# Two-layer cross-attention written as raw engine programs: unit pipeline, bf16 three-way split for scores, max shift through extra contraction rows, and 1.58-bit weights in layer 1

A Trainium2 kernel in raw Bass, reviewed for correctness before it was run.

## The reference

~~~python
import numpy as np
import jax
import jax.numpy as jnp
def _softmax(x, axis=-1):
    return jax.nn.softmax(x, axis=axis)
def _gelu(x):
    return jax.nn.gelu(x, approximate=True)
def _silu(x):
    return jax.nn.silu(x)
def _sigmoid(x):
    return jax.nn.sigmoid(x)
def _layernorm(x, axis=-1, eps=1e-05):
    m = jnp.mean(x, axis=axis, keepdims=True)
    v = jnp.var(x, axis=axis, keepdims=True)
    return (x - m) / jnp.sqrt(v + eps)
def _scatter_add(tgt, idx, src, axis=0):
    return tgt.at[idx].add(src)
def _segment_sum(src, seg, n):
    return jax.ops.segment_sum(src, seg, n)
kernel_name = 'mk_xattn_seq_d2_seqx_r4_41b850'
def setup_inputs(seed: int=0):
    np.random.seed(seed)
    _w = jnp.asarray
    def _rec_inputs():
        import jax
        import jax.numpy as jnp
        _rk = jax.random.key(seed)
        x = -0.0002928 + 1 * jax.random.normal(jax.random.fold_in(_rk, 1), (8, 512, 256), jnp.float32)
        _lenS = 512 - jax.random.randint(jax.random.fold_in(_rk, 7), (8,), 0, max(1, 512 // 4) + 1, jnp.int32)
        _lenS2 = 1024 - jax.random.randint(jax.random.fold_in(_rk, 8), (8,), 0, max(1, 1024 // 4) + 1, jnp.int32)
        _ctx_1024P = jax.random.normal(jax.random.fold_in(_rk, 11), (8, 16, 256), jnp.float32)
        _ctx_1024c = jax.random.dirichlet(jax.random.fold_in(_rk, 511), 0.3 * jnp.ones((16,), jnp.float32), (8, 1024))
        _ctx_1024t = jnp.einsum('bsk,bkd->bsd', _ctx_1024c, _ctx_1024P)
        _ctx_1024t = _ctx_1024t * jax.lax.rsqrt(jnp.mean(jnp.square(_ctx_1024t)) + 1e-12) * 0.953939
        ctx_1024 = -1.39393e-06 + 0.999914 * (_ctx_1024t + 0.3 * jax.random.normal(jax.random.fold_in(_rk, 611), (8, 1024, 256), jnp.float32))
        return (x, ctx_1024)
    x, ctx_1024 = _rec_inputs()
    def _L0_xattn_setup():
        import jax, jax.numpy as jnp
        import numpy as np
        D_MODEL = 256
        N_HEADS = 16
        D_K = D_MODEL // N_HEADS
        LN_EPS = 1e-05
        def _attention(query, key_value, W_qkv, b_qkv, W_o, b_o, ln_gamma, ln_beta):
            B, Sq, _ = query.shape
            Skv = key_value.shape[1]
            Wq, Wk, Wv = (W_qkv[:D_MODEL], W_qkv[D_MODEL:2 * D_MODEL], W_qkv[2 * D_MODEL:])
            bq, bk, bv = (b_qkv[:D_MODEL], b_qkv[D_MODEL:2 * D_MODEL], b_qkv[2 * D_MODEL:])
            Q = (query @ Wq.T + bq).reshape(B, Sq, N_HEADS, D_K).transpose(0, 2, 1, 3)
            K = (key_value @ Wk.T + bk).reshape(B, Skv, N_HEADS, D_K).transpose(0, 2, 1, 3)
            V = (key_value @ Wv.T + bv).reshape(B, Skv, N_HEADS, D_K).transpose(0, 2, 1, 3)
            scores = jnp.einsum('bhqd,bhkd->bhqk', Q.astype(jnp.float32), K.astype(jnp.float32))
            scores = scores / np.sqrt(D_K)
            attn = jax.nn.softmax(scores, axis=-1)
            context = jnp.einsum('bhqk,bhkd->bhqd', attn, V.astype(jnp.float32)).astype(query.dtype)
            context = context.transpose(0, 2, 1, 3).reshape(B, Sq, D_MODEL)
            output = context @ W_o.T + b_o
            x = output + query
            mu = jnp.mean(x, axis=-1, keepdims=True)
            var = jnp.mean(jnp.square(x - mu), axis=-1, keepdims=True)
            return (x - mu) / jnp.sqrt(var + LN_EPS) * ln_gamma + ln_beta
        key = jax.random.key(seed)
        ks = jax.random.split(key, 8)
        B, Sq, Skv = (2, 512, 512)
        scale = 1.0 / np.sqrt(D_MODEL)
        return {'query': jax.random.normal(ks[0], (B, Sq, D_MODEL), dtype=jnp.float32), 'key_value': jax.random.normal(ks[1], (B, Skv, D_MODEL), dtype=jnp.float32), 'W_qkv': jax.random.normal(ks[2], (3 * D_MODEL, D_MODEL), dtype=jnp.float32) * scale, 'b_qkv': jax.random.normal(ks[3], (3 * D_MODEL,), dtype=jnp.float32) * 0.01, 'W_o': jax.random.normal(ks[4], (D_MODEL, D_MODEL), dtype=jnp.float32) * scale, 'b_o': jax.random.normal(ks[5], (D_MODEL,), dtype=jnp.float32) * 0.01, 'ln_gamma': jnp.ones((D_MODEL,), dtype=jnp.float32), 'ln_beta': jnp.zeros((D_MODEL,), dtype=jnp.float32)}
    _L0_xattn_all = _L0_xattn_setup()
    _L0_xattn_in = {k: v for k, v in _L0_xattn_all.items() if k in ('W_qkv', 'b_qkv', 'W_o', 'b_o', 'ln_gamma', 'ln_beta')}
    del _L0_xattn_all
    def _L1_xattn_setup():
        import jax, jax.numpy as jnp
        import numpy as np
        D_MODEL = 256
        NUM_HEADS = 16
        HEAD_DIM = D_MODEL // NUM_HEADS
        SCALE = HEAD_DIM ** (-0.5)
        LN_EPS = 1e-05
        Q_EPS = 1e-05
        def bit_quant(W):
            gamma = jnp.mean(jnp.abs(W))
            Wq = jnp.clip(jnp.round(W / (gamma + Q_EPS)), -1.0, 1.0) * gamma
            return W + jax.lax.stop_gradient(Wq - W)
        def layer_norm(x, gamma, beta):
            mu = jnp.mean(x, axis=-1, keepdims=True)
            var = jnp.mean(jnp.square(x - mu), axis=-1, keepdims=True)
            return (x - mu) * jax.lax.rsqrt(var + LN_EPS) * gamma + beta
        key = jax.random.key(seed)
        ks = jax.random.split(key, 8)
        B, T, T_ctx, C = (4, 256, 512, D_MODEL)
        w_std = C ** (-0.5)
        return {'x': jax.random.normal(ks[0], (B, T, C), jnp.float32), 'context': jax.random.normal(ks[1], (B, T_ctx, C), jnp.float32), 'Wq': jax.random.normal(ks[2], (C, C), jnp.float32) * w_std, 'bq': jnp.zeros((C,), jnp.float32), 'Wk': jax.random.normal(ks[3], (C, C), jnp.float32) * w_std, 'bk': jnp.zeros((C,), jnp.float32), 'Wv': jax.random.normal(ks[4], (C, C), jnp.float32) * w_std, 'bv': jnp.zeros((C,), jnp.float32), 'Wo': jax.random.normal(ks[5], (C, C), jnp.float32) * w_std, 'bo': jnp.zeros((C,), jnp.float32), 'ln_gamma': jnp.ones((C,), jnp.float32), 'ln_beta': jnp.zeros((C,), jnp.float32)}
    _L1_xattn_all = _L1_xattn_setup()
    _L1_xattn_in = {k: v for k, v in _L1_xattn_all.items() if k in ('Wq', 'bq', 'Wk', 'bk', 'Wv', 'bv', 'Wo', 'bo', 'ln_gamma', 'ln_beta')}
    del _L1_xattn_all
    return {'x': x, 'ctx_1024': ctx_1024, 'L0_xattn_W_qkv': _L0_xattn_in['W_qkv'], 'L0_xattn_b_qkv': _L0_xattn_in['b_qkv'], 'L0_xattn_W_o': _L0_xattn_in['W_o'], 'L0_xattn_b_o': _L0_xattn_in['b_o'], 'L0_xattn_ln_gamma': _L0_xattn_in['ln_gamma'], 'L0_xattn_ln_beta': _L0_xattn_in['ln_beta'], 'L1_xattn_Wq': _L1_xattn_in['Wq'], 'L1_xattn_bq': _L1_xattn_in['bq'], 'L1_xattn_Wk': _L1_xattn_in['Wk'], 'L1_xattn_bk': _L1_xattn_in['bk'], 'L1_xattn_Wv': _L1_xattn_in['Wv'], 'L1_xattn_bv': _L1_xattn_in['bv'], 'L1_xattn_Wo': _L1_xattn_in['Wo'], 'L1_xattn_bo': _L1_xattn_in['bo'], 'L1_xattn_ln_gamma': _L1_xattn_in['ln_gamma'], 'L1_xattn_ln_beta': _L1_xattn_in['ln_beta']}
def reference(x, ctx_1024, L0_xattn_W_qkv, L0_xattn_b_qkv, L0_xattn_W_o, L0_xattn_b_o, L0_xattn_ln_gamma, L0_xattn_ln_beta, L1_xattn_Wq, L1_xattn_bq, L1_xattn_Wk, L1_xattn_bk, L1_xattn_Wv, L1_xattn_bv, L1_xattn_Wo, L1_xattn_bo, L1_xattn_ln_gamma, L1_xattn_ln_beta):
    import jax
    import jax.numpy as jnp
    def _L0_xattn_ref(query, key_value, W_qkv, b_qkv, W_o, b_o, ln_gamma, ln_beta):
        import jax, jax.numpy as jnp
        import numpy as np
        D_MODEL = 256
        N_HEADS = 16
        D_K = D_MODEL // N_HEADS
        LN_EPS = 1e-05
        def _attention(query, key_value, W_qkv, b_qkv, W_o, b_o, ln_gamma, ln_beta):
            B, Sq, _ = query.shape
            Skv = key_value.shape[1]
            Wq, Wk, Wv = (W_qkv[:D_MODEL], W_qkv[D_MODEL:2 * D_MODEL], W_qkv[2 * D_MODEL:])
            bq, bk, bv = (b_qkv[:D_MODEL], b_qkv[D_MODEL:2 * D_MODEL], b_qkv[2 * D_MODEL:])
            Q = (query @ Wq.T + bq).reshape(B, Sq, N_HEADS, D_K).transpose(0, 2, 1, 3)
            K = (key_value @ Wk.T + bk).reshape(B, Skv, N_HEADS, D_K).transpose(0, 2, 1, 3)
            V = (key_value @ Wv.T + bv).reshape(B, Skv, N_HEADS, D_K).transpose(0, 2, 1, 3)
            scores = jnp.einsum('bhqd,bhkd->bhqk', Q.astype(jnp.float32), K.astype(jnp.float32))
            scores = scores / np.sqrt(D_K)
            attn = jax.nn.softmax(scores, axis=-1)
            context = jnp.einsum('bhqk,bhkd->bhqd', attn, V.astype(jnp.float32)).astype(query.dtype)
            context = context.transpose(0, 2, 1, 3).reshape(B, Sq, D_MODEL)
            output = context @ W_o.T + b_o
            x = output + query
            mu = jnp.mean(x, axis=-1, keepdims=True)
            var = jnp.mean(jnp.square(x - mu), axis=-1, keepdims=True)
            return (x - mu) / jnp.sqrt(var + LN_EPS) * ln_gamma + ln_beta
        return _attention(query, key_value, W_qkv, b_qkv, W_o, b_o, ln_gamma, ln_beta)
    def _L1_xattn_ref(x, context, Wq, bq, Wk, bk, Wv, bv, Wo, bo, ln_gamma, ln_beta):
        import jax, jax.numpy as jnp
        import numpy as np
        D_MODEL = 256
        NUM_HEADS = 16
        HEAD_DIM = D_MODEL // NUM_HEADS
        SCALE = HEAD_DIM ** (-0.5)
        LN_EPS = 1e-05
        Q_EPS = 1e-05
        def bit_quant(W):
            gamma = jnp.mean(jnp.abs(W))
            Wq = jnp.clip(jnp.round(W / (gamma + Q_EPS)), -1.0, 1.0) * gamma
            return W + jax.lax.stop_gradient(Wq - W)
        def layer_norm(x, gamma, beta):
            mu = jnp.mean(x, axis=-1, keepdims=True)
            var = jnp.mean(jnp.square(x - mu), axis=-1, keepdims=True)
            return (x - mu) * jax.lax.rsqrt(var + LN_EPS) * gamma + beta
        B, T, C = x.shape
        T_ctx = context.shape[1]
        residual = x
        xn = layer_norm(x, ln_gamma, ln_beta)
        q = xn @ bit_quant(Wq).T + bq
        k = context @ bit_quant(Wk).T + bk
        v = context @ bit_quant(Wv).T + bv
        q = q.reshape(B, T, NUM_HEADS, HEAD_DIM)
        k = k.reshape(B, T_ctx, NUM_HEADS, HEAD_DIM)
        v = v.reshape(B, T_ctx, NUM_HEADS, HEAD_DIM)
        scores = jnp.einsum('bqhd,bkhd->bhqk', q, k) * SCALE
        probs = jax.nn.softmax(scores, axis=-1)
        out = jnp.einsum('bhqk,bkhd->bqhd', probs, v).reshape(B, T, C)
        return residual + (out @ bit_quant(Wo).T + bo)
    x = _L0_xattn_ref(x, ctx_1024, L0_xattn_W_qkv, L0_xattn_b_qkv, L0_xattn_W_o, L0_xattn_b_o, L0_xattn_ln_gamma, L0_xattn_ln_beta)
    x = _L1_xattn_ref(x, ctx_1024, L1_xattn_Wq, L1_xattn_bq, L1_xattn_Wk, L1_xattn_bk, L1_xattn_Wv, L1_xattn_bv, L1_xattn_Wo, L1_xattn_bo, L1_xattn_ln_gamma, L1_xattn_ln_beta)
    return x
_drawn_inputs = setup_inputs
def setup_inputs(seed=0):
    import zlib
    import numpy as np
    out = dict(_drawn_inputs(seed))
    spreads = {'L0_xattn_ln_gamma': (1.0, 0.2),
     'L0_xattn_ln_beta': (0.0, 0.1),
     'L1_xattn_bq': (0.0, 0.8),
     'L1_xattn_bk': (0.0, 0.8),
     'L1_xattn_bv': (0.0, 0.1),
     'L1_xattn_bo': (0.0, 0.1),
     'L1_xattn_ln_gamma': (1.0, 0.6),
     'L1_xattn_ln_beta': (0.0, 0.8)}
    factors = {'L0_xattn_b_qkv': 6.668, 'L0_xattn_b_o': 6.335}
    for name, (base, spread) in spreads.items():
        noise = np.random.default_rng([zlib.crc32(name.encode()), seed]).standard_normal(out[name].shape)
        drawn = base * np.exp(spread * noise) if base else spread * noise
        out[name] = jnp.asarray(drawn.astype(out[name].dtype))
    for name, factor in factors.items():
        out[name] = (out[name] * factor).astype(out[name].dtype)
    return out
~~~

## The kernel

A first version; none has passed the check yet.

The kernel runs sixteen (layer, batch) units as one software pipeline over five engine programs, with a runtime loop over the six middle batches of each layer. Scores use 96 bf16 contraction rows, six products of three-way split Q and K, for near-fp32 accuracy. Two further rows add the negated row maximum, so the exponential needs only a scale. Projections, V placement and row maxima for the next group or unit, and the output projection of the previous unit, fill in around the score and PV steps.

~~~python
from contextlib import ExitStack
import concourse.bass as bass
from concourse import mybir
ALU = mybir.AluOpType
ACT = mybir.ActivationFunctionType
AX = mybir.AxisListType
F32 = mybir.dt.float32
BF16 = mybir.dt.bfloat16
P = 128
B, SQ, SK, D, H = 8, 512, 1024, 256, 16
DH = D // H
GH = 4
NG = H // GH
QB = SQ // P
KB = SK // P
NC = D // P
BANK = 512
KH = SK // BANK
K_PART = (0, 1, 2, 0, 1, 0)
Q_PART = (0, 0, 0, 1, 1, 2)
NT = len(K_PART)
ROWS = NT * DH
SROWS = ROWS + 2
LN_EPS = 1e-5
QUANT_EPS = 1e-5
SCALE = float(DH) ** -0.5
HALF_TILES = KH + 1
TILES = NC * HALF_TILES
NEXT_MAX = (6, 6, 5, 5, 5, 5, 0, 0)
Q, K, V, O = range(4)
def prep_items(layer):
    rows = [("xnT", c) for c in range(NC)] if layer == 1 else []
    return (rows + [("k", 0, 0), ("k", 0, 1), ("q", 0), ("v", 0)],
            [("v", 1), ("v", 2)],
            [("k", 1, 0), ("k", 1, 1), ("q", 1), ("v", 3)],
            [])
def max_items(g):
    return [("max", g, h, qb, kh) for h in range(GH) for qb in range(QB) for kh in range(KH)]
class Unit:
    def __init__(self, index, layer, batch, w0, parity, before, after):
        self.index, self.layer, self.batch = index, layer, batch
        self.w0, self.parity, self.before, self.after = w0, parity, before, after
        self.plan = {}
        for g in range(NG):
            todo = max_items((g + 1) % NG) if g + 1 < NG or after is not None else []
            late = [("maxT", (g + 1) % NG)] if todo else []
            if after is not None:
                late += prep_items(after)[g]
            if g == 1 and before is not None:
                late += [("o", 0), ("o", 1)]
            for kb, n in enumerate(NEXT_MAX):
                self.plan[g, kb], todo = todo[:n], todo[n:]
            half = (len(late) + 1) // 2
            self.plan[g, KB - 2] += late[:half]
            self.plan[g, KB - 1] += late[half:]
        self.order = [item for at in sorted(self.plan) for item in self.plan[at]]
        self.number = {item: n for n, item in enumerate(self.order)}
    def work(self, item):
        return self.w0 + self.number[item]
    def slot(self, item):
        return (self.parity + self.number[item]) % 2
class Prologue(Unit):
    def __init__(self):
        self.index, self.layer, self.batch, self.w0, self.parity = -1, 0, -1, 0, 0
        self.before, self.after = None, 0
        self.order = [i for group in prep_items(0) for i in group] + max_items(0) + [("maxT", 0)]
        self.number = {item: n for n, item in enumerate(self.order)}
def plan_units():
    prologue = Prologue()
    w = len(prologue.order)
    entries = []
    for layer in range(2):
        for batch in (0, 1, B - 1):
            before = None if layer == 0 and batch == 0 else (0 if batch == 0 else layer)
            after = (1 if layer == 0 else None) if batch == B - 1 else layer
            n = len(Unit(0, layer, batch, 0, 0, before, after).order)
            entries.append((layer, batch, w, n, before, after))
            w += n * (B - 2 if batch == 1 else 1)
            assert batch != 1 or n % 2 == 0
    return prologue, entries
def xattn_two_layers(nc, a, out):
    x_in = {0: a["x"], 1: nc.dram_tensor("layer0_out", (B, SQ, D), F32, kind="Internal").ap()}
    x_out = {0: x_in[1], 1: out}
    prologue, entries = plan_units()
    def run_units(eng, body):
        for layer, batch, w, n, before, after in entries:
            if batch == 1:
                with eng.Fori(1, B - 1) as i:
                    body(Unit(i + layer * B if layer else i, layer, i, (i - 1) * n + w, w % 2, before, after))
            else:
                body(Unit(layer * B + batch, layer, batch, w, w % 2, before, after))
    with ExitStack() as ctx:
        def sb(name, shape, dt=F32):
            return ctx.enter_context(nc.sbuf_tensor(name, shape, dt))
        def sem(name):
            return ctx.enter_context(nc.semaphore(name))
        k6 = sb("k6", [P, H, SK], BF16)
        q6 = sb("q6", [P, H, SQ], BF16)
        vx = sb("vx", [P, NG, KB, GH, 2 * DH])
        probs = sb("probs", [P, 2, GH, SQ])
        ctx_t = sb("ctx_t", [P, NC, SK])
        x_t = sb("x_t", [P, NC, SQ])
        full = sb("full", [P, 2, BANK])
        rest = sb("rest", [P, BANK])
        ks = sb("ks", [P, NC, 3, SK], BF16)
        qs = sb("qs", [P, NC, 3, SQ], BF16)
        vs = sb("vs", [P, KB, D])
        rows = sb("rows", [P, QB, D])
        rows_n = sb("rows_n", [P, QB, D])
        o_raw = sb("o_raw", [P, 2, SQ])
        num = sb("num", [P, SQ])
        den = sb("den", [P, SQ])
        rden = sb("rden", [P, SQ])
        attn_t = sb("attn_t", [P, NC, SQ])
        res = sb("res", [P, QB, D])
        resb = sb("resb", [P, QB, D])
        y = sb("y", [P, QB, D])
        fin = sb("fin", [P, QB, D])
        negmax = sb("negmax", [P, KH, GH * QB])
        nm = sb("nm", [P, GH * QB])
        nm_parts = sb("nm_parts", [P, 2, GH * QB], BF16)
        nm_t = sb("nm_t", [2 * GH * QB, P], BF16)
        stats = sb("stats", [P, 2, QB, 6])
        mv = sb("mv", [P, 2, QB, 2])
        var = sb("var", [P, 2, QB])
        rstd = sb("rstd", [P, 2, QB])
        wts = sb("wts", [P, 2, 4, NC, D])
        absum = sb("absum", [P, 4])
        gam = sb("gam", [P, 4])
        thr = sb("thr", [P, 2, 4])
        tern = sb("tern", [P, 2, NC, D])
        ones = sb("ones", [P, P])
        eye = sb("eye", [P, P])
        eyeb = sb("eyeb", [P, P], BF16)
        mhalf = sb("mhalf", [P, QB])
        bqk = sb("bqk", [P, 2, 2, NC])
        bv = sb("bv", [P, 2, D])
        bo = sb("bo", [P, 2, D])
        ln0 = sb("ln0", [P, 2, D])
        ln1 = sb("ln1", [P, 2, NC])
        ps = ctx.enter_context(nc.psum_tensor("ps", [P, 2, 2 * BANK], F32))
        pw = ctx.enter_context(nc.psum_tensor("pw", [P, 2, BANK], F32))
        po = ctx.enter_context(nc.psum_tensor("po", [P, 2, BANK], F32))
        const_in = sem("const_in")
        wts_in = [sem(f"wts_in{l}") for l in range(2)]
        ctx_in = sem("ctx_in")
        x_t_in = sem("x_t_in")
        rows_in = sem("rows_in")
        res_in = sem("res_in")
        restacked = [sem(f"restacked{g}") for g in range(NG)]
        max_placed = sem("max_placed")
        o_moved = [sem(f"o_moved{p}") for p in range(2)]
        stored = sem("stored")
        consts_set = sem("consts_set")
        ones_set = sem("ones_set")
        abs_summed = sem("abs_summed")
        total_ready = sem("total_ready")
        quant_link = sem("quant_link")
        work_full = sem("work_full")
        work_done = sem("work_done")
        scores_full = sem("scores_full")
        probs_ready = sem("probs_ready")
        pv_done = sem("pv_done")
        o_copied = sem("o_copied")
        high_done = sem("high_done")
        split_link = sem("split_link")
        split_done = sem("split_done")
        v_placed = sem("v_placed")
        max_link = sem("max_link")
        max_split = sem("max_split")
        attn_link = sem("attn_link")
        attn_ready = sem("attn_ready")
        resb_ready = sem("resb_ready")
        stat_link = sem("stat_link")
        var_ready = sem("var_ready")
        norm_link = sem("norm_link")
        fin_ready = sem("fin_ready")
        rstat_link = sem("rstat_link")
        rvar_ready = sem("rvar_ready")
        rnorm_link = sem("rnorm_link")
        rows_ready = sem("rows_ready")
        settled = {e: sem(f"settled_{e}") for e in ("sp", "dve", "pool")}
        def settle(eng, name):
            eng.sem_inc(settled[name], 1)
        def wait(eng, sem, count):
            if not isinstance(count, int) or count > 0:
                eng.wait_ge(sem, count)
                if eng is nc.sync and not isinstance(count, int):
                    settle(eng, "sp")
        block = ctx.enter_context(nc.Block())
        N_CONST = 9
        W_LAST = entries[-1][2] + entries[-1][3]
        W_END = W_LAST + 2
        def rows_of(dram, batch):
            return dram[batch].rearrange("(t p) d -> p t d", p=P)
        @block.sync
        def _(sp):
            def load_inputs(layer, batch):
                sp.dma_start(ctx_t[:], a["ctxT"][batch].rearrange("(c p) n -> p c n", p=P)).then_inc(ctx_in, 16)
                if layer == 0:
                    sp.dma_start(x_t[:], a["xT"][batch].rearrange("(c p) n -> p c n", p=P)).then_inc(x_t_in, 16)
            def restack(index, g):
                half, lane = g // 2, 64 * (g % 2)
                wait(sp, split_done, index * TILES + (half + 1) * HALF_TILES)
                for t in range(NT):
                    sp.dma_start(k6[DH * t:DH * t + DH, GH * g:GH * g + GH, :],
                                 ks[lane:lane + 64, half, K_PART[t], :]).then_inc(restacked[g], 16)
                    sp.dma_start(q6[DH * t:DH * t + DH, GH * g:GH * g + GH, :],
                                 qs[lane:lane + 64, half, Q_PART[t], :]).then_inc(restacked[g], 16)
            def place_max(u, g):
                wait(sp, work_done, u.work(("maxT", g)) + 1)
                sp.dma_start(q6[ROWS:SROWS, GH * g:GH * g + GH, :], nm_t[:, :]).then_inc(max_placed, 16)
            def move_o(index, g):
                wait(sp, o_copied, index * NG + g + 1)
                wait(sp, attn_ready, index * NC + g // 2)
                lane = 64 * (g % 2)
                for c, t in ((0, num), (1, den)):
                    sp.dma_start(t[lane:lane + 64, :], o_raw[c:P:2, g % 2, :]).then_inc(o_moved[g % 2], 16)
            def load_residual(index, layer, batch):
                wait(sp, resb_ready, index)
                if layer == 1:
                    wait(sp, stored, batch * 16 + 16)
                sp.dma_start(res[:], rows_of(x_in[layer], batch)).then_inc(res_in, 16)
            load_inputs(0, 0)
            sp.dma_start(bqk[:].rearrange("p l k c -> p (l k c)"), a["bqk"]).then_inc(const_in, 16)
            sp.dma_start(eye[:], a["eye"]).then_inc(const_in, 16)
            for l in range(2):
                sp.dma_start(bv[:, l, :], a["bv"][l:l + 1, :].to_broadcast([P, D])).then_inc(const_in, 16)
                sp.dma_start(bo[:, l, :], a["bo"][l:l + 1, :].to_broadcast([P, D])).then_inc(const_in, 16)
                sp.dma_start(ln0[:, l, :], a["ln0"][l:l + 1, :].to_broadcast([P, D])).then_inc(const_in, 16)
            sp.dma_start(ln1[:].rearrange("p k c -> p (k c)"), a["ln1"]).then_inc(const_in, 16)
            for g in range(NG):
                restack(0, g)
            place_max(prologue, 0)
            def unit(u):
                U = u.index
                if u.after is not None:
                    wait(sp, work_done, u.w0)
                    next_batch = 0 if u.after != u.layer else u.batch + 1
                    load_inputs(u.after, next_batch)
                    if u.after == 1:
                        if u.layer == 1:
                            wait(sp, rows_ready, U - (B - 1))
                        wait(sp, stored, next_batch * 16 + 16)
                        sp.dma_start(rows[:], rows_of(x_in[1], next_batch)).then_inc(rows_in, 16)
                if u.before is not None:
                    last_batch = B - 1 if u.before != u.layer else u.batch - 1
                    move_o(U - 1, NG - 1)
                    wait(sp, scores_full, U * (NG * KB * 2))
                    restack(U, NG - 1)
                    load_residual(U - 1, u.before, last_batch)
                for g in range(NG):
                    if g > 0:
                        move_o(U, g - 1)
                        if u.after is not None:
                            wait(sp, scores_full, U * (NG * KB * 2) + g * KB * 2)
                            restack(U + 1, g - 1)
                    if g + 1 < NG or u.after is not None:
                        place_max(u, (g + 1) % NG)
                if u.before is not None:
                    if u.before == 0:
                        wait(sp, fin_ready, U)
                    else:
                        wait(sp, work_done, u.work(("o", 1)) + 1)
                    sp.dma_start(rows_of(x_out[u.before], last_batch), fin[:]).then_inc(stored, 16)
            run_units(sp, unit)
            move_o(2 * B - 1, NG - 1)
            load_residual(2 * B - 1, 1, B - 1)
            wait(sp, work_done, W_END)
            sp.dma_start(rows_of(out, B - 1), fin[:]).then_inc(stored, 16)
            wait(sp, stored, 2 * B * 16)
        @block.tensor
        def _(pe):
            def start_work(u, item):
                wait(pe, work_done, u.work(item) - 1)
                return pw[:, u.slot(item), :]
            def o_proj(dst, layer, o):
                for j in range(2):
                    qb = 2 * o + j
                    for c in range(NC):
                        mm = nc.tensor.matmul(dst[:, D * j:D * j + D], attn_t[:, c, P * qb:P * qb + P],
                                              wts[:, layer, O, c, :], start=(c == 0), stop=(c == NC - 1))
                return mm
            def work(u, item):
                dst = start_work(u, item)
                kind, nl, U = item[0], u.after, u.index
                if kind == "max":
                    _, g, h, qb, kh = item
                    if (h, qb, kh) == (0, 0, 0):
                        pe.wait_ge(restacked[g], (U + (g == 0)) * (2 * NT * 16) + 2 * NT * 16)
                    s = GH * g + h
                    mm = nc.tensor.matmul(dst, q6[0:ROWS, s, P * qb:P * qb + P],
                                          k6[0:ROWS, s, BANK * kh:BANK * kh + BANK], start=True, stop=True)
                elif kind == "maxT":
                    pe.wait_ge(max_split, U * NG + (item[1] or NG) + 1)
                    mm = nc.tensor.transpose(dst.bitcast(BF16)[0:2 * GH * QB, 0:P],
                                             nm_parts[:].rearrange("p k n -> p (k n)"), eyeb[:])
                elif kind == "xnT":
                    pe.wait_ge(rows_ready, U - (B - 1) + 1)
                    for qb in range(QB):
                        mm = nc.tensor.transpose(dst[:, P * qb:P * qb + P],
                                                 rows_n[:, qb, P * item[1]:P * item[1] + P], eye[:])
                elif kind == "k":
                    _, half, kh = item
                    if (half, kh) == (0, 0):
                        pe.wait_ge(ctx_in, U * 16 + 32)
                    for c in range(NC):
                        mm = nc.tensor.matmul(dst, wts[:, nl, K, c, P * half:P * half + P],
                                              ctx_t[:, c, BANK * kh:BANK * kh + BANK],
                                              start=(c == 0), stop=(c == NC - 1))
                elif kind == "q":
                    half = item[1]
                    if half == 0:
                        if nl == 0:
                            pe.wait_ge(x_t_in, U * 16 + 32)
                        else:
                            pe.wait_ge(work_done, u.work(("xnT", NC - 1)) + 1)
                    for c in range(NC):
                        mm = nc.tensor.matmul(dst, wts[:, nl, Q, c, P * half:P * half + P], x_t[:, c, :],
                                              start=(c == 0), stop=(c == NC - 1))
                elif kind == "v":
                    for j in range(2):
                        kb = 2 * item[1] + j
                        for c in range(NC):
                            mm = nc.tensor.matmul(dst[:, D * j:D * j + D], ctx_t[:, c, P * kb:P * kb + P],
                                                  wts[:, nl, V, c, :], start=(c == 0), stop=(c == NC - 1))
                else:
                    if item[1] == 0:
                        pe.wait_ge(attn_ready, U * NC)
                    mm = o_proj(dst, u.before, item[1])
                mm.then_inc(work_full, 1)
            def scores(u, g, kb, p):
                step = u.index * (NG * KB) + (g * KB + kb)
                if kb == 0 and p == 0:
                    pe.wait_ge(max_placed, (u.index * NG + g + 1) * 16)
                wait(pe, probs_ready, step * 2 + (p - 1))
                for j in range(2):
                    s = GH * g + 2 * p + j
                    mm = nc.tensor.matmul(ps[:, p, BANK * j:BANK * j + BANK],
                                          k6[0:SROWS, s, P * kb:P * kb + P], q6[0:SROWS, s, :],
                                          start=True, stop=True)
                mm.then_inc(scores_full, 1)
            def values(index, g, kb):
                if kb == 0:
                    pe.wait_ge(v_placed, index * NG + g + 1)
                    wait(pe, o_copied, index * NG + (g - 1))
                pe.wait_ge(probs_ready, index * (NG * KB * 2) + (g * KB + kb + 1) * 2)
                for h in range(GH):
                    mm = nc.tensor.matmul(po[32 * h:32 * h + 32, g % 2, :], vx[:, g, kb, h, :],
                                          probs[:, kb % 2, h, :], start=(kb == 0), stop=(kb == KB - 1))
                mm.then_inc(pv_done, 1)
            pe.wait_ge(const_in, N_CONST * 16)
            pe.wait_ge(wts_in[0], 4 * 16)
            pe.wait_ge(consts_set, 1)
            for item in prologue.order:
                work(prologue, item)
            pe.wait_ge(abs_summed, 4)
            nc.tensor.matmul(po[:, 1, 0:4], ones[:], absum[:], start=True, stop=True).then_inc(total_ready, 1)
            def unit(u):
                for g in range(NG):
                    for kb in range(KB):
                        items = u.plan[g, kb]
                        third = (len(items) + 2) // 3
                        scores(u, g, kb, 0)
                        for item in items[:third]:
                            work(u, item)
                        scores(u, g, kb, 1)
                        for item in items[third:2 * third]:
                            work(u, item)
                        if kb > 0:
                            values(u.index, g, kb - 1)
                        elif g > 0:
                            values(u.index, g - 1, KB - 1)
                        elif u.before is not None:
                            values(u.index - 1, NG - 1, KB - 1)
                        for item in items[2 * third:]:
                            work(u, item)
            run_units(pe, unit)
            values(2 * B - 1, NG - 1, KB - 1)
            pe.wait_ge(attn_ready, 2 * B * NC)
            for o in range(2):
                pe.wait_ge(work_done, W_LAST + o - 1)
                o_proj(pw[:, (W_LAST + o) % 2, :], 1, o).then_inc(work_full, 1)
        @block.scalar
        def _(act):
            for l in range(2):
                for m in range(4):
                    act.dma_start(wts[:, l, m, :, :], a["wts"][l, m].rearrange("(c p) n -> p c n", p=P)
                                  ).then_inc(wts_in[l], 16)
            def copy_o(index, g):
                act.wait_ge(pv_done, index * (NG * KB) + (g + 1) * KB)
                wait(act, o_moved[g % 2], (index * NC + g // 2) * 32)
                nc.scalar.copy(o_raw[:, g % 2, :], po[:, g % 2, :]).then_inc(o_copied, 1)
            def unit(u):
                for g in range(NG):
                    for kb in range(KB):
                        step = u.index * (NG * KB) + (g * KB + kb)
                        wait(act, pv_done, step - 1)
                        for p in range(2):
                            act.wait_ge(scores_full, step * 2 + (p + 1))
                            nc.scalar.activation(probs[:, kb % 2, 2 * p:2 * p + 2, :].rearrange("p h n -> p (h n)"),
                                                 ps[:, p, :], ACT.Exp, scale=SCALE).then_inc(probs_ready, 1)
                        if kb == 0 and g > 0:
                            copy_o(u.index, g - 1)
                        elif kb == 0 and u.before is not None:
                            copy_o(u.index - 1, NG - 1)
            run_units(act, unit)
            copy_o(2 * B - 1, NG - 1)
        @block.vector
        def _(dve):
            nc.vector.memset(ones[:], 1.0)
            nc.vector.memset(mhalf[:], -0.5)
            nc.vector.memset(k6[ROWS:SROWS, :, :], 1.0)
            nc.vector.memset(vx[:, :, :, :, 1:2 * DH:2], 1.0)
            dve.wait_ge(const_in, N_CONST * 16)
            nc.vector.tensor_copy(eyeb[:], eye[:]).then_inc(consts_set, 1)
            def work(u, item):
                src = pw[:, u.slot(item), :]
                kind, nl, U, n = item[0], u.after, u.index, u.work(item)
                dve.wait_ge(work_full, n + 1)
                if kind == "max":
                    _, g, h, qb, kh = item
                    nc.vector.tensor_reduce(negmax[:, kh, QB * h + qb:QB * h + qb + 1], src, AX.X, ALU.max,
                                            negate=True).then_inc(work_done, 1)
                    if (h, qb, kh) == (GH - 1, QB - 1, KH - 1):
                        split_max(u, g, n + 1)
                elif kind == "maxT":
                    wait(dve, max_placed, (U * NG + (item[1] or NG)) * 16)
                    nc.vector.tensor_copy(nm_t[:], src.bitcast(BF16)[0:2 * GH * QB, 0:P]).then_inc(work_done, 1)
                elif kind == "xnT":
                    c = item[1]
                    nc.vector.tensor_scalar(x_t[:, c, :], src, ln1[:, 0, c:c + 1], ln1[:, 1, c:c + 1],
                                            ALU.mult, ALU.add).then_inc(work_done, 1)
                elif kind in "kq":
                    half, kh = item[1], item[2] if kind == "k" else KH
                    parts = ks[:, half, :, BANK * kh:BANK * kh + BANK] if kind == "k" else qs[:, half, :, :]
                    at = half * HALF_TILES + kh
                    wait(dve, split_done, (U + 1) * TILES + (at - 1))
                    b = K if kind == "k" else Q
                    nc.vector.tensor_scalar(full[:, at % 2, :], src, bqk[:, nl, b, half:half + 1], None,
                                            ALU.add).then_inc(work_done, 1)
                    dve.wait_ge(work_done, n + 1)
                    nc.vector.tensor_copy(parts[:, 0, :], full[:, at % 2, :]).then_inc(high_done, 1)
                elif kind == "v":
                    if item[1] == 0:
                        wait(dve, v_placed, (U + 1) * NG)
                    nc.vector.tensor_tensor(vs[:, 2 * item[1]:2 * item[1] + 2, :],
                                            src.rearrange("p (j n) -> p j n", j=2),
                                            bv[:, nl:nl + 1, :].to_broadcast([P, 2, D]),
                                            ALU.add).then_inc(work_done, 1)
                else:
                    empty_o(src, u.before, U, item[1])
                    if item[1] == 1 and u.before == 0:
                        variance(y, 0, u.work(item) + 1, stat_link, (U - 1) * 5, var_ready)
            def empty_o(src, layer, index, o):
                if o == 0:
                    dve.wait_ge(resb_ready, index)
                    if layer == 0:
                        wait(dve, fin_ready, index - 1)
                    else:
                        dve.wait_ge(stored, (index - 1) * 16)
                dst = y if layer == 0 else fin
                nc.vector.tensor_tensor(dst[:, 2 * o:2 * o + 2, :], src.rearrange("p (j n) -> p j n", j=2),
                                        resb[:, 2 * o:2 * o + 2, :], ALU.add).then_inc(work_done, 1)
            def variance(t, s, n, link, at, ready):
                if n is not None:
                    dve.wait_ge(work_done, n)
                for qb in range(QB):
                    nc.vector.bn_stats(stats[:, s, qb, :], t[:, qb, :]).then_inc(link, 1)
                dve.wait_ge(link, at + QB)
                settle(dve, "dve")
                for qb in range(QB):
                    last = nc.vector.bn_aggr(mv[:, s, qb, :], stats[:, s, qb, :])
                last.then_inc(link, 1)
                dve.wait_ge(link, at + QB + 1)
                nc.vector.tensor_scalar(var[:, s, :], mv[:, s, :, 1], LN_EPS, None, ALU.add).then_inc(ready, 1)
            def split_max(u, g, n):
                count = u.index * NG + (g or NG)
                dve.wait_ge(work_done, n)
                nc.vector.tensor_tensor(nm[:], negmax[:, 0, :], negmax[:, 1, :], ALU.min).then_inc(max_link, 1)
                dve.wait_ge(max_link, count * 2 + 1)
                nc.vector.tensor_copy(nm_parts[:, 0, :], nm[:]).then_inc(max_link, 1)
                dve.wait_ge(max_link, count * 2 + 2)
                nc.vector.tensor_tensor(nm_parts[:, 1, :], nm[:], nm_parts[:, 0, :],
                                        ALU.subtract).then_inc(max_split, 1)
            def normalize_attn(index, half):
                for p in range(2):
                    dve.wait_ge(o_moved[p], (index * NC + half + 1) * 32)
                nc.vector.reciprocal(rden[:], den[:]).then_inc(attn_link, 1)
                dve.wait_ge(attn_link, index * NC + half + 1)
                nc.vector.tensor_tensor(attn_t[:, half, :], num[:], rden[:], ALU.mult).then_inc(attn_ready, 1)
            for item in prologue.order:
                work(prologue, item)
            dve.wait_ge(wts_in[1], 4 * 16)
            for m in range(4):
                nc.vector.tensor_reduce(absum[:, m:m + 1], wts[:, 1, m, :, :].rearrange("p c n -> p (c n)"),
                                        AX.X, ALU.add, apply_absolute_value=True).then_inc(abs_summed, 1)
            dve.wait_ge(total_ready, 1)
            nc.vector.tensor_scalar(gam[:], po[:, 1, 0:4], 1.0 / (D * D), None, ALU.mult).then_inc(quant_link, 1)
            dve.wait_ge(quant_link, 1)
            for s, sign in ((0, 0.5), (1, -0.5)):
                nc.vector.tensor_scalar(thr[:, s, :], gam[:], QUANT_EPS, sign, ALU.add, ALU.mult
                                        ).then_inc(quant_link, 1)
            def quantize(m):
                at = 3 + 5 * m
                w = wts[:, 1, m, :, :]
                g1 = gam[:, m:m + 1]
                dve.wait_ge(quant_link, at)
                nc.vector.tensor_scalar(tern[:, 0], w, thr[:, 0, m:m + 1], g1, ALU.is_gt, ALU.mult
                                        ).then_inc(quant_link, 1)
                nc.vector.tensor_scalar(tern[:, 1], w, thr[:, 1, m:m + 1], g1, ALU.is_lt, ALU.mult
                                        ).then_inc(quant_link, 1)
                dve.wait_ge(quant_link, at + 2)
                nc.vector.tensor_tensor(tern[:, 0], tern[:, 0], tern[:, 1], ALU.subtract).then_inc(quant_link, 1)
                dve.wait_ge(quant_link, at + 3)
                nc.vector.tensor_tensor(tern[:, 0], tern[:, 0], w, ALU.subtract).then_inc(quant_link, 1)
                dve.wait_ge(quant_link, at + 4)
                nc.vector.tensor_tensor(w, w, tern[:, 0], ALU.add).then_inc(quant_link, 1)
            def unit(u):
                for g in range(NG):
                    for kb in range(KB):
                        for item in u.plan[g, kb]:
                            work(u, item)
                        if g == 0 and kb == 1 and u.after == 1:
                            count = u.index - (B - 1)
                            dve.wait_ge(rows_in, count * 16 + 16)
                            variance(rows, 1, None, rstat_link, count * 5, rvar_ready)
                        if g == 0 and kb == 4 and u.before is not None:
                            normalize_attn(u.index - 1, 1)
                        if g == 2 and kb == 4:
                            normalize_attn(u.index, 0)
                        if kb == 5 and u.before is None:
                            quantize(g)
            run_units(dve, unit)
            normalize_attn(2 * B - 1, 1)
            for o in range(2):
                dve.wait_ge(work_full, W_LAST + o + 1)
                empty_o(pw[:, (W_LAST + o) % 2, :], 1, 2 * B, o)
        @block.gpsimd
        def _(pool):
            def split(index, at):
                half, kh = at // HALF_TILES, at % HALF_TILES
                parts = ks[:, half, :, BANK * kh:BANK * kh + BANK] if kh < KH else qs[:, half, :, :]
                t = full[:, at % 2, :]
                n = index * TILES + at
                pool.wait_ge(high_done, n + 1)
                wait(pool, split_done, n)
                nc.gpsimd.tensor_tensor(rest[:], t, parts[:, 0, :], ALU.subtract).then_inc(split_link, 1)
                pool.wait_ge(split_link, n * 2 + 1)
                settle(pool, "pool")
                nc.gpsimd.tensor_copy(parts[:, 1, :], rest[:]).then_inc(split_link, 1)
                pool.wait_ge(split_link, n * 2 + 2)
                nc.gpsimd.tensor_tensor(parts[:, 2, :], rest[:], parts[:, 1, :], ALU.subtract
                                        ).then_inc(split_done, 1)
            def place_v(g):
                settle(pool, "pool")
                nc.gpsimd.tensor_copy(vx[:, g, :, :, 0:2 * DH:2],
                                      vs[:, :, GH * DH * g:GH * DH * (g + 1)].rearrange(
                                          "p k (h d) -> p k h d", h=GH)).then_inc(v_placed, 1)
            def add_bias(index, layer):
                pool.wait_ge(res_in, index * 16 + 16)
                nc.gpsimd.tensor_tensor(resb[:], res[:], bo[:, layer:layer + 1, :].to_broadcast([P, QB, D]),
                                        ALU.add).then_inc(resb_ready, 1)
            def standardize(dst, src, s, link, at, ready=None):
                nc.gpsimd.tensor_tensor(rstd[:, s, :], var[:, s, :], mhalf[:], ALU.pow).then_inc(link, 1)
                pool.wait_ge(link, at + 1)
                settle(pool, "pool")
                for qb in range(QB):
                    last = nc.gpsimd.tensor_scalar(dst[:, qb, :], src[:, qb, :], mv[:, s, qb, 0:1],
                                                   rstd[:, s, qb:qb + 1], ALU.subtract, ALU.mult)
                last.then_inc(ready or link, 1)
            pool.wait_ge(const_in, N_CONST * 16)
            for at in range(TILES):
                split(0, at)
            pool.wait_ge(consts_set, 1)
            pool.wait_ge(work_done, prologue.work(("v", 3)) + 1)
            for g in range(NG):
                place_v(g)
            def unit(u):
                U = u.index
                if u.before is not None:
                    pool.wait_ge(pv_done, U * (NG * KB))
                    place_v(NG - 1)
                if u.after == 1:
                    pool.wait_ge(rvar_ready, U - (B - 1) + 1)
                    pool.wait_ge(work_done, u.w0)
                    standardize(rows_n, rows, 1, rnorm_link, U - (B - 1), rows_ready)
                if u.after is not None:
                    for at in range(HALF_TILES):
                        split(U + 1, at)
                if u.before is not None:
                    pool.wait_ge(work_done, u.w0)
                    add_bias(U - 1, u.before)
                if u.before == 0:
                    pool.wait_ge(var_ready, U)
                    standardize(y, y, 0, norm_link, (U - 1) * 3)
                    pool.wait_ge(norm_link, (U - 1) * 3 + 2)
                    nc.gpsimd.tensor_tensor(y[:], y[:], ln0[:, 0:1, :].to_broadcast([P, QB, D]), ALU.mult
                                            ).then_inc(norm_link, 1)
                    pool.wait_ge(norm_link, (U - 1) * 3 + 3)
                    wait(pool, stored, (U - 1) * 16)
                    nc.gpsimd.tensor_tensor(fin[:], y[:], ln0[:, 1:2, :].to_broadcast([P, QB, D]), ALU.add
                                            ).then_inc(fin_ready, 1)
                if u.after is not None:
                    for at in range(HALF_TILES, TILES):
                        split(U + 1, at)
                    pool.wait_ge(work_done, u.work(("v", 3)) + 1)
                    for g in range(NG - 1):
                        pool.wait_ge(pv_done, U * (NG * KB) + (g + 1) * KB)
                        place_v(g)
            run_units(pool, unit)
            pool.wait_ge(work_done, W_LAST)
            add_bias(2 * B - 1, 1)
def kernel(**inputs):
    import numpy as np
    import concourse.bacc as _bacc
    from concourse import mybir as _mybir
    from concourse.bass_utils import run_bass_kernel_spmd as _run
    i = {k: np.asarray(v) for k, v in inputs.items()}
    perm = np.arange(D).reshape(NC, 2, GH, DH).transpose(0, 1, 3, 2).reshape(-1)
    w0 = i["L0_xattn_W_qkv"]
    b0 = i["L0_xattn_b_qkv"]
    wts = np.stack([
        np.stack([w0[:D][perm].T, w0[D:2 * D][perm].T, w0[2 * D:].T, i["L0_xattn_W_o"].T]),
        np.stack([i["L1_xattn_Wq"][perm].T, i["L1_xattn_Wk"][perm].T, i["L1_xattn_Wv"].T, i["L1_xattn_Wo"].T]),
    ])
    bqk = np.stack([b0[:D][perm], b0[D:2 * D][perm], i["L1_xattn_bq"][perm], i["L1_xattn_bk"][perm]])
    arrays = {
        "x": i["x"],
        "xT": i["x"].transpose(0, 2, 1),
        "ctxT": i["ctx_1024"].transpose(0, 2, 1),
        "wts": wts,
        "bqk": bqk.reshape(4 * NC, P).T,
        "bv": np.stack([b0[2 * D:], i["L1_xattn_bv"]]),
        "bo": np.stack([i["L0_xattn_b_o"], i["L1_xattn_bo"]]),
        "ln0": np.stack([i["L0_xattn_ln_gamma"], i["L0_xattn_ln_beta"]]),
        "ln1": np.stack([i["L1_xattn_ln_gamma"], i["L1_xattn_ln_beta"]]).reshape(2 * NC, P).T,
        "eye": np.eye(P, dtype=np.float32),
    }
    nc = _bacc.Bacc("TRN2", target_bir_lowering=False, num_devices=1)
    feeds, args = {}, {}
    for name, v in arrays.items():
        v = np.ascontiguousarray(v)
        feeds[f"in_{name}"] = v
        args[name] = nc.dram_tensor(f"in_{name}", v.shape, _mybir.dt.from_np(v.dtype), kind="ExternalInput").ap()
    out = nc.dram_tensor("out_0", (B, SQ, D), _mybir.dt.float32, kind="ExternalOutput").ap()
    xattn_two_layers(nc, args, out)
    r = _run(nc, [feeds], core_ids=[0])
    return r.results[0]["out_0"]
~~~

## The check

The check is the build for the chip, then a run in the instruction-level simulator with its race detector on. The run must end, and the outputs must be finite and agree with the reference within bounds. The ways it can end:

A. it passes
B. a data race: two accesses to the same memory (SBUF, PSUM or DRAM) that nothing orders, a PSUM bank conflict among them
C. a semaphore race: a wait that different increments can meet, or an increment or clear that is not ordered with a wait and can change what the wait sees
D. deadlock or hang: instructions wait on each other for ever, whether the build finds the cycle, the simulator stops, or the run times out
E. NaN or inf turns up in an output or on the way
F. wrong values: finite, but they differ from the reference by more than the check allows
G. a read of memory that was never written or still holds another tile's data, or an access out of bounds
H. the build refuses the kernel: no space, an operand or instruction that the hardware rules do not allow, or a check of the builder such as low-precision accumulation
I. the chip stops the program with an error

## The review, before the run

**Counts.** The prologue has 43 work items. The units have 142, 144 (six times), 146, 146, 146 (six times) and 101. That gives `W_LAST` = 2318 and `W_END` = 2320. Both looped lengths are even, so `w % 2` is the right static parity for `pw`. `NEXT_MAX` sums to 32 = GH·QB·KH.

**PSUM.** `ps`, `pw` and `po` fill exactly eight banks.
- `pw`: PE waits `work_done >= work-1`, so the item two back has been read.
- `ps`: `step * 2 + (p - 1)` is the count after the previous exp of that half.
- `po`: `o_copied >= index*NG + g-1` means group g-2 is copied out.
- The gamma total in `po[:, 1, 0:4]` is read by DVE before any unit-0 item. PE waits on unit-0 `work_done` long before `values(0, 1, 0)`.
- The four heads accumulate in one bank but in separate 32-partition quadrants. The Trainium skill's "PSUM — Partial Sum Buffer" page makes the start clear per bank and quadrant, so they do not disturb one another.

**k6/q6.** `restack(U+1, g-1)` waits `scores_full >= U*64 + g*16`, so all scores of that group are done. Group 3 waits `U*64` at the next unit's start. PE waits for all 12 DMAs (192) before the first max item. `place_max` follows `maxT`, which PE issues after the group's old scores.

**ks/qs.** Half 0 is rewritten at g=0, kb 6–7. PE has already waited for `restacked[1]` at g=0, kb 0, and DVE follows through `work_full`. Half 1 is rewritten at g=2, after `restacked[3]`. `full` is guarded by `split_done >= (U+1)*6 + at-1`.

**V.** `v_placed` is 4 after the prologue, then three for the next unit plus one at its start. PE's `index*NG+g+1` and DVE's `(U+1)*NG` both match. `place_v` waits for `pv_done` of the group it overwrites.

**Output path.** `o_raw`, `num`/`den` and `attn_t` form a closed chain through `o_moved`, `attn_ready` and the o items. `fin` is rewritten only after `stored >= (U-1)*16`. `resb` waits for `work_done >= u.w0`. Layer-0 DRAM reads wait for `batch*16+16`.

**DMA semaphores.** Each has one batch in flight, and every wait asks for that batch's full total, so partial completions cannot mix.

**Deadlock.** SP's order within a unit is loads, `move_o(U-1,3)`, `restack(U,3)`, residual, then per-group work. Each wait is met by an earlier PE, DVE, ACT or Pool position, or by SP's own earlier stores. `normalize_attn(U,0)` at g=2, kb 4 needs `move_o(U,1)`. That move needs the copy at g=2, kb 0 and follows `place_max(u,2)`. The tail closes: 64 copies, `attn_ready` 32, `res_in` 256, `stored` 256.

**Same-engine dependences.** The reduce, split, bn_stats/bn_aggr, reciprocal and quantize chains each wait on a link semaphore. For quantize, 3+5m matches five increments per call.

**Layouts and numerics.** `perm` puts row 64·(g%2)+4d+h in the projected K and Q, which matches the `[16,4,n]` restack destination. Row k·16+4h+qb of `nm_t` matches `[2,4,512]`. Even/odd rows of `o_raw` give numerator and denominator in (h, d) order, as the unpermuted Wo expects. Ternary thresholds use strict compares at half of gamma+eps. This agrees with round-half-even at the tie.

**Initialisation and space.** Rows 96:98 of `k6` and the odd columns of `vx` are set before `consts_set`, for which PE and Pool wait. SBUF use is about 190 KiB per partition, under the usable 208 KiB on the skill's "SBUF — State Buffer" page.

**Least trust.** The builder has to accept DMA pairs of unequal shape, such as `nm_t[:, :]` into `[2,4,512]`, and the Pool `ALU.pow`. It also has to accept matmul output at partition 96, which the skill's "TensorE: Matmul & The Clock Gate" page allows, and register-valued waits without `settle`. After that come the open accumulation groups sharing a `po` bank.

Chances: A 0.61, B 0.09, C 0.03, D 0.05, E 0.02, F 0.06, G 0.02, H 0.11, I 0.01.

Forecast: A

## The result

The version passed the check.

## Why

The pass shows that the build took every instruction, that the run ended, that the race detector found nothing and that the values held. The mechanisms below are read from the code. No earlier try and no run with a part left out is shown, so every slip named here is not run.

**`pw` inside the runtime loop.** The two work banks are picked at build time by `return (self.parity + self.number[item]) % 2`, while the work number contains the loop variable. This holds because each looped unit has 144 or 146 items, so every trip starts on the same parity. `assert batch != 1 or n % 2 == 0` guards it. Without that assert, an odd count would put the first item of each later trip in the bank of the item just before it, which `wait(pe, work_done, u.work(item) - 1)` does not cover.

**`probs`.** ACT fills slot `kb % 2` after `wait(act, pv_done, step - 1)`. That count means the values matmuls through step-2, the last user of the slot, are done. KB is 8, so the alternation continues across groups. With `step - 2` instead, this wait would no longer cover that last read. The order would then rest on PE finishing its matmuls in program order, because `scores(u, g, kb, 0)`, whose `scores_full` ACT awaits, is issued after that read.

**`po`.** All four heads accumulate in one bank between `start=(kb == 0)` and `stop=(kb == KB - 1)`. Each head owns a 32-partition quadrant, because `vx` interleaves 16 value columns with 16 columns of ones. A start therefore clears no other head's bits. If two heads shared a quadrant, their two groups open at once would not be independent. The bank itself is guarded by `wait(pe, o_copied, index * NG + (g - 1))`, which covers group g-2.

**`k6` and `q6`.** SP overwrites group g-1 for the next unit only after `scores_full` reaches `U*64 + g*16`, when all scores of that group are finished. PE then waits for all twelve copies (192) at the group's first `max` item. The shift rows are separate: `place_max` writes rows 96:98, and the scores wait for `(u.index * NG + g + 1) * 16`.

**The maximum shift.** Row k·16+4h+qb of `nm_t` lands on `[2, 4, 512]` in flat order. Its two bf16 parts need not equal the maximum exactly. Every key of a query receives the same shift, so it cancels between numerator and denominator. Swapping h and qb in `QB * h + qb` would give queries another row's maximum. That would still cancel mathematically, but exponentials could overflow or all underflow.

**Store and reload.** Layer 1 reads batch b of the intermediate tensor only after `stored` reaches `b*16 + 16`. `fin` is rewritten for U only after `(U-1)*16`.

**Normalisation chains.** `standardize` with its affine steps raises `norm_link` three times per unit, matching `(U - 1) * 3`. `variance` raises its link five times, matching `(U - 1) * 5`.

**Not settled.** The evidence does not give the error margin against the bounds. It does not say what the `settled` increments do, since no engine waits on those semaphores, or whether the version would pass without them.

## On a chip

The pass does not show how closely a chip's `ACT.Exp` and the Pool engine's `ALU.pow` follow the simulator's arithmetic, nor how the program behaves under real DMA and engine timing. Nothing shown settles this; that these two operations matter to the result rests on the code, where every probability and both layer norms pass through them.

## The review in hindsight

The forecast was right, and the deciding step was counting. The review totalled the work items to `W_LAST` = 2318, saw that both looped lengths are even, and so justified the static `pw` parity. It then matched waits with increments for `scores_full`, `restacked`, `v_placed` and `quant_link`, and walked SP's program order for a deadlock.

One real gap: `probs` is never discussed, although it is a double buffer shared by ACT and PE at all 512 steps. The line that closes it is `wait(act, pv_done, step - 1)`, paired with PE's wait on `probs_ready`; a short count would have settled it.

The ending is also uneven. The `po` accumulation groups appear under least trust after the quadrant argument had already closed them. The larger doubt, 0.11 on H, concerned what the builder accepts, DMA pairs of unequal shape and Pool `ALU.pow` among it. The code alone could not resolve that, and the pass did.

## What to carry to other kernels

When a buffer slot is chosen at build time inside a runtime loop, count the uses per trip and check that the total is a multiple of the number of slots. When several accumulation groups, each with its own start, are open in one PSUM bank on trn2, check that no two share a 32-partition quadrant, since a start clears the bits of the bank across the quadrants it writes. For each shared buffer, turn the wait into "which earlier use is now finished", and list the buffers so that none is skipped.
